# Serialising the Pool fills, replacing the separator waits with semaphore increments, and widening two Vector scratch buffers in the audio-tower kernel

A Trainium2 kernel in raw Bass, reviewed for correctness before it was run.

## The reference

~~~python
import numpy as np
import jax
import jax.numpy as jnp
def _softmax(x, axis=-1):
    return jax.nn.softmax(x, axis=axis)
def _gelu(x):
    return jax.nn.gelu(x, approximate=True)
def _silu(x):
    return jax.nn.silu(x)
def _sigmoid(x):
    return jax.nn.sigmoid(x)
def _layernorm(x, axis=-1, eps=1e-05):
    m = jnp.mean(x, axis=axis, keepdims=True)
    v = jnp.var(x, axis=axis, keepdims=True)
    return (x - m) / jnp.sqrt(v + eps)
def _scatter_add(tgt, idx, src, axis=0):
    return tgt.at[idx].add(src)
def _segment_sum(src, seg, n):
    return jax.ops.segment_sum(src, seg, n)
kernel_name = 'mk_audio_tower_d1_tok_audfeat512_r4_4482fa'
def setup_inputs(seed: int=0):
    np.random.seed(seed)
    _w = jnp.asarray
    def _rec_inputs():
        import jax
        import jax.numpy as jnp
        _rk = jax.random.key(seed)
        x = -0.000301925 + 1.00003 * jax.random.normal(jax.random.fold_in(_rk, 1), (16, 500, 80), jnp.float32)
        return x
    x = _rec_inputs()
    def _L0_tok_setup():
        import jax, jax.numpy as jnp
        import numpy as np
        B, T, F_IN = (128, 500, 80)
        F_OUT = 128
        K = 5
        DIL = 1
        EPS = 1e-05
        key = jax.random.key(seed)
        k1, k2, k3 = jax.random.split(key, 3)
        x = jax.random.normal(k1, (B, T, F_IN), dtype=jnp.float32)
        W = jax.random.normal(k2, (F_OUT, K * F_IN), dtype=jnp.float32) * 0.02
        b = jax.random.normal(k3, (F_OUT,), dtype=jnp.float32) * 0.02
        gamma = jnp.ones((F_OUT,), dtype=jnp.float32)
        beta = jnp.zeros((F_OUT,), dtype=jnp.float32)
        return {'x': x, 'W': W, 'b': b, 'gamma': gamma, 'beta': beta}
    _L0_tok_all = _L0_tok_setup()
    _L0_tok_in = {k: v for k, v in _L0_tok_all.items() if k in ('W', 'b', 'gamma', 'beta')}
    del _L0_tok_all
    def _L0_attn_setup():
        import jax, jax.numpy as jnp
        import numpy as np
        B, S, D, H, E = (8, 256, 128, 8, 64)
        key = jax.random.key(seed)
        k0, k1, k2, k3, k4 = jax.random.split(key, 5)
        x = jax.random.normal(k0, (B, S, D), dtype=jnp.float32)
        Wq = jax.random.normal(k1, (H, D, E), dtype=jnp.float32) * 0.05
        Wk = jax.random.normal(k2, (H, D, E), dtype=jnp.float32) * 0.05
        Wv = jax.random.normal(k3, (H, D, D), dtype=jnp.float32) * 0.05
        Wlt = jax.random.normal(k4, (H * D, D), dtype=jnp.float32) * 0.05
        return {'x': x, 'Wq': Wq, 'Wk': Wk, 'Wv': Wv, 'Wlt': Wlt}
    _L0_attn_all = _L0_attn_setup()
    _L0_attn_in = {k: v for k, v in _L0_attn_all.items() if k in ('Wq', 'Wk', 'Wv', 'Wlt')}
    del _L0_attn_all
    def _L0_ffn_setup():
        import jax, jax.numpy as jnp
        import numpy as np
        B, S, D, H, E = (4, 512, 128, 8, 8)
        FF = 4 * D
        HD = D // H
        EPS = 1e-05
        def _layernorm(x, g, b):
            mu = jnp.mean(x, axis=-1, keepdims=True)
            var = jnp.mean((x - mu) ** 2, axis=-1, keepdims=True)
            return (x - mu) * jax.lax.rsqrt(var + EPS) * g + b
        key = jax.random.key(seed)
        ks = jax.random.split(key, 16)
        s = 0.02
        return {'x': jax.random.normal(ks[0], (B, S, D), dtype=jnp.float32), 'ln1_g': jnp.ones((D,), jnp.float32), 'ln1_b': jnp.zeros((D,), jnp.float32), 'Wq': jax.random.normal(ks[1], (D, D), jnp.float32) * s, 'bq': jnp.zeros((D,), jnp.float32), 'Wk': jax.random.normal(ks[2], (D, D), jnp.float32) * s, 'bk': jnp.zeros((D,), jnp.float32), 'Wv': jax.random.normal(ks[3], (D, D), jnp.float32) * s, 'bv': jnp.zeros((D,), jnp.float32), 'Wo': jax.random.normal(ks[4], (D, D), jnp.float32) * s, 'bo': jnp.zeros((D,), jnp.float32), 'gate_W': jax.random.normal(ks[5], (D, E), jnp.float32) * s, 'gate_b': jnp.zeros((E,), jnp.float32), 'W1': jax.random.normal(ks[6], (E, D, FF), jnp.float32) * s, 'b1': jnp.zeros((E, FF), jnp.float32), 'W2': jax.random.normal(ks[7], (E, FF, D), jnp.float32) * s, 'b2': jnp.zeros((E, D), jnp.float32)}
    _L0_ffn_all = _L0_ffn_setup()
    _L0_ffn_in = {k: v for k, v in _L0_ffn_all.items() if k in ('ln1_g', 'ln1_b', 'Wq', 'bq', 'Wk', 'bk', 'Wv', 'bv', 'Wo', 'bo', 'gate_W', 'gate_b', 'W1', 'b1', 'W2', 'b2')}
    del _L0_ffn_all
    return {'x': x, 'L0_tok_W': _L0_tok_in['W'], 'L0_tok_b': _L0_tok_in['b'], 'L0_tok_gamma': _L0_tok_in['gamma'], 'L0_tok_beta': _L0_tok_in['beta'], 'L0_attn_Wq': _L0_attn_in['Wq'], 'L0_attn_Wk': _L0_attn_in['Wk'], 'L0_attn_Wv': _L0_attn_in['Wv'], 'L0_attn_Wlt': _L0_attn_in['Wlt'], 'L0_ffn_ln1_g': _L0_ffn_in['ln1_g'], 'L0_ffn_ln1_b': _L0_ffn_in['ln1_b'], 'L0_ffn_Wq': _L0_ffn_in['Wq'], 'L0_ffn_bq': _L0_ffn_in['bq'], 'L0_ffn_Wk': _L0_ffn_in['Wk'], 'L0_ffn_bk': _L0_ffn_in['bk'], 'L0_ffn_Wv': _L0_ffn_in['Wv'], 'L0_ffn_bv': _L0_ffn_in['bv'], 'L0_ffn_Wo': _L0_ffn_in['Wo'], 'L0_ffn_bo': _L0_ffn_in['bo'], 'L0_ffn_gate_W': _L0_ffn_in['gate_W'], 'L0_ffn_gate_b': _L0_ffn_in['gate_b'], 'L0_ffn_W1': _L0_ffn_in['W1'], 'L0_ffn_b1': _L0_ffn_in['b1'], 'L0_ffn_W2': _L0_ffn_in['W2'], 'L0_ffn_b2': _L0_ffn_in['b2']}
def reference(x, L0_tok_W, L0_tok_b, L0_tok_gamma, L0_tok_beta, L0_attn_Wq, L0_attn_Wk, L0_attn_Wv, L0_attn_Wlt, L0_ffn_ln1_g, L0_ffn_ln1_b, L0_ffn_Wq, L0_ffn_bq, L0_ffn_Wk, L0_ffn_bk, L0_ffn_Wv, L0_ffn_bv, L0_ffn_Wo, L0_ffn_bo, L0_ffn_gate_W, L0_ffn_gate_b, L0_ffn_W1, L0_ffn_b1, L0_ffn_W2, L0_ffn_b2):
    import jax
    import jax.numpy as jnp
    def _L0_tok_ref(x, W, b, gamma, beta):
        import jax, jax.numpy as jnp
        import numpy as np
        B, T, F_IN = (128, 500, 80)
        F_OUT = 128
        K = 5
        DIL = 1
        EPS = 1e-05
        Tp = T - DIL * (K - 1)
        frames = jnp.stack([x[:, i * DIL:i * DIL + Tp, :] for i in range(K)], axis=2)
        Wk = W.reshape(F_OUT, K, F_IN)
        y = jnp.einsum('btkf,okf->bto', frames, Wk) + b
        y = jax.nn.relu(y)
        mean = jnp.mean(y, axis=(0, 1))
        var = jnp.var(y, axis=(0, 1))
        y = (y - mean) * jax.lax.rsqrt(var + EPS) * gamma + beta
        return y
    def _L0_attn_ref(x, Wq, Wk, Wv, Wlt):
        import jax, jax.numpy as jnp
        import numpy as np
        B, S, D, H, E = (8, 256, 128, 8, 64)
        b, s, d = x.shape
        h, _, e = Wq.shape
        q = jnp.einsum('bsd,hde->bhse', x, Wq)
        k = jnp.einsum('bsd,hde->bhse', x, Wk)
        v = jnp.einsum('bsd,hdf->bhsf', x, Wv)
        s_a = jnp.einsum('bhie,bhje->bhij', k, q) / e
        attn = jax.nn.softmax(s_a, axis=-1)
        ax = jnp.einsum('bhtf,bhit->bhfi', v, attn)
        a_x = ax.transpose(0, 2, 1, 3).reshape(b, d, h * s)
        a_flat = a_x.reshape(-1, h * d)
        out = a_flat @ Wlt
        return out.reshape(b, s, d)
    def _L0_ffn_ref(x, ln1_g, ln1_b, Wq, bq, Wk, bk, Wv, bv, Wo, bo, gate_W, gate_b, W1, b1, W2, b2):
        import jax, jax.numpy as jnp
        import numpy as np
        B, S, D, H, E = (4, 512, 128, 8, 8)
        FF = 4 * D
        HD = D // H
        EPS = 1e-05
        def _layernorm(x, g, b):
            mu = jnp.mean(x, axis=-1, keepdims=True)
            var = jnp.mean((x - mu) ** 2, axis=-1, keepdims=True)
            return (x - mu) * jax.lax.rsqrt(var + EPS) * g + b
        b, s, d = x.shape
        q = (x @ Wq + bq).reshape(b, s, H, HD)
        k = (x @ Wk + bk).reshape(b, s, H, HD)
        v = (x @ Wv + bv).reshape(b, s, H, HD)
        scores = jnp.einsum('bqhd,bkhd->bhqk', q, k) / jnp.sqrt(jnp.float32(HD))
        attn = jax.nn.softmax(scores, axis=-1)
        o = jnp.einsum('bhqk,bkhd->bqhd', attn, v).reshape(b, s, d) @ Wo + bo
        h = _layernorm(x + o, ln1_g, ln1_b)
        t = h.reshape(b * s, d)
        probs = jax.nn.softmax(t @ gate_W + gate_b, axis=-1)
        idx = jnp.argmax(probs, axis=-1)
        gw = jnp.max(probs, axis=-1)
        hid = jax.nn.gelu(jnp.einsum('nd,edf->enf', t, W1) + b1[:, None, :])
        out_all = jnp.einsum('enf,efd->end', hid, W2) + b2[:, None, :]
        onehot = jax.nn.one_hot(idx, E, dtype=t.dtype)
        out = jnp.einsum('ne,end->nd', onehot, out_all)
        out = out * gw[:, None]
        return out.reshape(b, s, d)
    h = _L0_tok_ref(x, L0_tok_W, L0_tok_b, L0_tok_gamma, L0_tok_beta)
    h = h + _L0_attn_ref(_layernorm(h, axis=-1), L0_attn_Wq, L0_attn_Wk, L0_attn_Wv, L0_attn_Wlt)
    h = h + _L0_ffn_ref(_layernorm(h, axis=-1), L0_ffn_ln1_g, L0_ffn_ln1_b, L0_ffn_Wq, L0_ffn_bq, L0_ffn_Wk, L0_ffn_bk, L0_ffn_Wv, L0_ffn_bv, L0_ffn_Wo, L0_ffn_bo, L0_ffn_gate_W, L0_ffn_gate_b, L0_ffn_W1, L0_ffn_b1, L0_ffn_W2, L0_ffn_b2)
    return h
_drawn_inputs = setup_inputs
def setup_inputs(seed=0):
    import zlib
    import numpy as np
    out = dict(_drawn_inputs(seed))
    spreads = {'L0_tok_gamma': (1.0, 0.2),
     'L0_tok_beta': (0.0, 0.1),
     'L0_ffn_ln1_g': (1.0, 0.6),
     'L0_ffn_ln1_b': (0.0, 0.8),
     'L0_ffn_bq': (0.0, 0.8),
     'L0_ffn_bk': (0.0, 0.8),
     'L0_ffn_bv': (0.0, 0.8),
     'L0_ffn_bo': (0.0, 0.8),
     'L0_ffn_gate_b': (0.0, 0.518),
     'L0_ffn_b1': (0.0, 0.8),
     'L0_ffn_b2': (0.0, 0.487)}
    factors = {'L0_attn_Wq': 8.0,
     'L0_attn_Wk': 8.0,
     'L0_ffn_Wq': 8.0,
     'L0_ffn_Wk': 8.0,
     'L0_ffn_Wv': 8.0,
     'L0_ffn_Wo': 8.0,
     'L0_ffn_gate_W': 3.186,
     'L0_ffn_W1': 5.835,
     'L0_ffn_W2': 5.301}
    for name, (base, spread) in spreads.items():
        noise = np.random.default_rng([zlib.crc32(name.encode()), seed]).standard_normal(out[name].shape)
        drawn = base * np.exp(spread * noise) if base else spread * noise
        out[name] = jnp.asarray(drawn.astype(out[name].dtype))
    for name, factor in factors.items():
        out[name] = (out[name] * factor).astype(out[name].dtype)
    return out
~~~

## The kernel before

This version failed with a data race:

~~~text
RaceCondition: Serialization hazard (Pool instruction with Q7 core 4 writing SBUF partitions 64-79 then Pool instruction with Q7 core 0 writing SBUF partitions 64-79): the earlier instruction is Pool instruction #5 and engine Pool is only synchronized with Pool instructions through #4 when the current instruction issues; two Q7 cores both reading, or both writing, the same 16 SBUF partitions at the same time can corrupt data and hang the Pool engine (seen on trn2 hardware). Make the Pool engine wait for the earlier instruction's completion before it issues the current one.
Earlier instruction:
I-2674 :  PL Memset wait:S[z1_kept]>=16 out=[dt.float32@val_set+128:[[4128, 124], [129, 32]]] mode=Const constant=1065353216 
Current instruction:
I-2675 :  PL Memset out=[dt.float32@yb_set+31744:[[496, 32], [1, 496]]] mode=Const constant=1065353216  update:S[ones_set]++1
~~~

Parts that the change does not touch are left out, as marked.

~~~python
from contextlib import ExitStack
import concourse.bass as bass
import numpy as np
from concourse import mybir
ALU = mybir.AluOpType
ACT = mybir.ActivationFunctionType
AX = mybir.AxisListType
F32 = mybir.dt.float32
F32R = mybir.dt.float32r
I32 = mybir.dt.int32
B, T, FIN, D, TAPS = 16, 500, 80, 128, 5
S = T - TAPS + 1
NT = 4
R = S // NT
H1, E1 = 8, 64
H2, E2 = 8, 16
G2 = H2 // 4
NE, FF = 8, 512
NC = FF // 128
SEG = H1 * S // 128
EPS = 1e-5
RSQRT_SEED = float(0x5F3759DF)
PADW = 640
C_ID, C_BLK, C_MHI, C_MLO, C_ONE4, C_REV = 0, 128, 624, 625, 626, 632
C_END = C_REV + NT * NE
A_WQ, A_WK, A_WV, A_WLT = 0, 1024, 2048, 3072
A_END = 4096
P_WQ, P_WK, P_WV, P_WO, P_GW = 0, 256, 512, 640, 768
P_BQ, P_BK = 776, 778
P_END = 780
Q_BV, Q_BO, Q_G, Q_BETA, Q_GB, Q_B2 = 0, 128, 256, 384, 512, 520
Q_END = Q_B2 + NE * D
N_W, N_B, N_GAMMA, N_BETA = 0, TAPS * D, TAPS * D + 1, TAPS * D + 2
N_END = TAPS * D + 3
M_W1, M_W2, M_B1 = 0, NE * FF, 2 * NE * FF
M_END = 2 * NE * FF + NE * NC
def offset(h):
    return (h * S) % 128
def pieces(h):
# ... lines 40 to 43 left out
class Steps:
    def __init__(self, eng, sem):
        self.eng, self.sem, self.before, self.n = eng, sem, 0, 0
    def loop(self, i, per):
        self.outer, self.per = self.n, per
        self.before, self.n = i * per + self.outer, 0
    def end(self, trips):
        assert self.n == self.per, (self.n, self.per)
        self.before, self.n = 0, self.outer + trips * self.per
    def did(self, ins):
        ins.then_inc(self.sem, 1)
        self.n += 1
    def wait(self):
        self.eng.wait_ge(self.sem, self.before + self.n)
def tower(nc, xt, conv_w, att1_w, att2_w, rows_w, moe_w, consts, out):
    with ExitStack() as whole:
        def sem(name):
            return whole.enter_context(nc.semaphore(name))
        def sb(name, shape, dt=F32, ctx=whole):
            return ctx.enter_context(nc.sbuf_tensor(name, shape, dt))
        def psum(name, shape):
            return whole.enter_context(nc.psum_tensor(name, shape, F32))
# ... lines 66 to 90 left out
        early.close()
        a1 = ExitStack()
        w_hi = sb("w_hi", [128, A_WLT], F32R, ctx=a1)
        w_lo = sb("w_lo", [128, A_WLT], F32R, ctx=a1)
        wlt = sb("wlt", [128, H1, D], ctx=a1)
        z_hi = sb("z_hi", [128, S], F32R, ctx=a1)
        z_lo = sb("z_lo", [128, S], F32R, ctx=a1)
        xa = sb("xa", [128, S], F32R, ctx=a1)
        xb = sb("xb", [128, S], F32R, ctx=a1)
        ya = sb("ya", [128, S], F32R, ctx=a1)
        yb = sb("yb", [128, S], F32R, ctx=a1)
        val = sb("val", [R, NT, H1, D + 1], ctx=a1)
        prob = [sb(f"prob{i}", [R, NT, PADW], ctx=a1) for i in range(2)]
        mixed = sb("mixed", [128, D * SEG], ctx=a1)
        raw = mixed[:, 0:A_WLT]
        rden = sb("rden", [128, 3], ctx=a1)
        a1.close()
        a2 = ExitStack()
        w2a = sb("w2a", [128, P_END], ctx=a2)
        v_hi = sb("v_hi", [128, P_WV], F32R, ctx=a2)
        v_lo = sb("v_lo", [128, P_WV], F32R, ctx=a2)
        zc = sb("zc", [128, S], ctx=a2)
        zc_hi = sb("zc_hi", [128, S], F32R, ctx=a2)
        zc_lo = sb("zc_lo", [128, S], F32R, ctx=a2)
        q_hi = sb("q_hi", [128, S], F32R, ctx=a2)
# ... lines 116 to 119 left out
        kb = [sb(f"kb{i}", [128, S], F32R, ctx=a2) for i in range(2)]
        qa = [sb(f"qa{i}", [128, S], F32R, ctx=a2) for i in range(4)]
        qb = [sb(f"qb{i}", [128, S], F32R, ctx=a2) for i in range(4)]
        val2 = sb("val2", [R, NT, H2, 32], ctx=a2)
        prob2 = [sb(f"prob2_{i}", [R, NT, S], ctx=a2) for i in range(4)]
        o4 = sb("o4", [128, S], ctx=a2)
        rden2 = sb("rden2", [R, NT * 4], ctx=a2)
        o_tok = sb("o_tok", [R, NT, D], ctx=a2)
        o_feat = sb("o_feat", [128, S], ctx=a2)
        u = sb("u", [R, NT, D], ctx=a2)
        tc = sb("tc", [128, S], ctx=a2)
        lg = sb("lg", [R, NT, NE], ctx=a2)
        lmax = sb("lmax", [R, NT], ctx=a2)
        lexp = sb("lexp", [R, NT, NE], ctx=a2)
        lden = sb("lden", [R, NT], ctx=a2)
        pick = sb("pick", [R, NT, NE], ctx=a2)
        a2.close()
        a3 = ExitStack()
        hid = [sb(f"hid{i}", [128, NC, S], ctx=a3) for i in range(2)]
        acc = [sb(f"acc{i}", [R, NT, D], ctx=a3) for i in range(2)]
        term = sb("term", [R, NT, D], ctx=a3)
        gb_now = sb("gb_now", [R, NT, NE], ctx=a3)
        a3.close()
        sc = psum("sc", [128, NT, 512])
        px = psum("px", [128, 512])
        py = psum("py", [128, 512])
        po = [psum("po0", [128, 512]), psum("po1", [128, 512])]
        def tiles(bank, w=D):
            return bank[0:R, 0:NT * w].rearrange("p (t n) -> p t n", t=NT)
        d_x = [sem(f"d_x{i}") for i in range(4)]
        d_cw, d_cst, d_a1, d_a2, d_rows, d_moe = (sem(n) for n in ("d_cw", "d_cst", "d_a1", "d_a2", "d_rows", "d_moe"))
        d_out = [sem("d_out0"), sem("d_out1")]
        dve_step = sem("dve_step")
        pool_step = sem("pool_step")
        conv_done, relu_done, stats_done, bn_ready = (sem(n) for n in ("conv_done", "relu_done", "stats_done", "bn_ready"))
        bn_applied, h1_turned, h1_kept, z1_ready, z1_turned, z1_kept = (sem(n) for n in (
            "bn_applied", "h1_turned", "h1_kept", "z1_ready", "z1_turned", "z1_kept"))
        w1_split, ones_set = sem("w1_split"), sem("ones_set")
        z_split, x_made, y_made, x_hi, y_hi, x_lo, y_lo = (sem(n) for n in (
            "z_split", "x_made", "y_made", "x_hi", "y_hi", "x_lo", "y_lo"))
        v_made, v_kept, s_made, max_done, max_turned, max_kept, st_made, exp_done = (sem(n) for n in (
            "v_made", "v_kept", "s_made", "max_done", "max_turned", "max_kept", "st_made", "exp_done"))
        pads_zero, seg_made, seg_kept, head_mixed, lt_made, h2_kept, z2_ready, z2_turned, z2_kept = (sem(n) for n in (
            "pads_zero", "seg_made", "seg_kept", "head_mixed", "lt_made", "h2_kept", "z2_ready", "z2_turned", "z2_kept"))
        w2_split, zc_split, q_made, k_made, q_hi_done, k_hi_done, q_mixed, k_mixed = (sem(n) for n in (
            "w2_split", "zc_split", "q_made", "k_made", "q_hi_done", "k_hi_done", "q_mixed", "k_mixed"))
        qab_done, v2_made, v2_kept, s2_made, max2_done, max2_turned, max2_kept = (sem(n) for n in (
            "qab_done", "v2_made", "v2_kept", "s2_made", "max2_done", "max2_turned", "max2_kept"))
        st2_made, exp2_done, o4_made, o4_kept, o4_turned, o_tok_done, of_turned, of_kept = (sem(n) for n in (
            "st2_made", "exp2_done", "o4_made", "o4_kept", "o4_turned", "o_tok_done", "of_turned", "of_kept"))
        wo_made, t_ready, t_turned, t_kept, lg_made, lsub_done, lexp_done, gates_kept, zeroed = (sem(n) for n in (
            "wo_made", "t_ready", "t_turned", "t_kept", "lg_made", "lsub_done", "lexp_done", "gates_kept", "zeroed"))
        hid_made, gelu_done, y_moe_made, y_moe_used, acc_done = (sem(n) for n in (
            "hid_made", "gelu_done", "y_moe_made", "y_moe_used", "acc_done"))
        def apart(eng):
            eng.wait_ge(d_cst, 16)
        def feat_b(b):
            return feat[:, bass.ds(b * S, S)]
        NSEG_GROUPS = (SEG + 2) // 3
        A_PART, B_PART = 3, 4
        xw = w_hi[:, :].rearrange("p (w h n) -> p w h n", w=3, h=H1)
        xwl = w_lo[:, :].rearrange("p (w h n) -> p w h n", w=3, h=H1)
        def groups_in(h, a, b):
            return [w // 3 for w, _, _, last in pieces(h)[a:b] if last and (w % 3 == 2 or w == SEG - 1)]
        out_v = out.rearrange("b (t p) d -> p (b t) d", p=R)
        block = whole.enter_context(nc.Block())
        @block.sync
        def _(sp):
            sp.dma_start(cw[:, :], conv_w).then_inc(d_cw, 16)
            for i in range(4):
                n = B * T // 4
                sp.dma_start(xin[:, i * n:(i + 1) * n], xt[:, i * n:(i + 1) * n]).then_inc(d_x[i], 16)
            sp.dma_start(cst[:, :], consts).then_inc(d_cst, 16)
            sp.dma_start(rows[:, :], rows_w).then_inc(d_rows, 16)
            sp.dma_start(moe[:, :], moe_w).then_inc(d_moe, 16)
# ... lines 195 to 199 left out
            with sp.Fori(0, B // 2) as i:
                for k in range(2):
                    sp.wait_ge(acc_done, i * 2 + k + 1)
                    sp.dma_start(out_v[:, bass.ds((i * 2 + k) * NT, NT), :], acc[k][:, :, :]).then_inc(d_out[k], 16)
            sp.wait_ge(d_out[0], 16 * B // 2)
            sp.wait_ge(d_out[1], 16 * B // 2)
        @block.tensor
        def _(pe):
# ... lines 208 to 210 left out
            with pe.Fori(0, B // 2) as i:
                for k in range(2):
# ... lines 213 to 218 left out
                    mm.then_inc(conv_done, 1)
            pe.wait_ge(d_cst, 16)
            with pe.Fori(0, B) as b:
                pe.wait_ge(bn_applied, b + 1)
                pe.wait_ge(h1_kept, b)
                for t in range(NT):
                    mm = pe.transpose(tiles(px)[:, t, :], h1f[:, t * R:(t + 1) * R], ident)
                mm.then_inc(h1_turned, 1)
                pe.wait_ge(z1_ready, b + 1)
# ... lines 228 to 231 left out
            pe.wait_ge(w1_split, 2)
            pe.wait_ge(ones_set, 1)
            def split_product(dst, lhs_hi, lhs_lo, rhs_hi, rhs_lo):
                pe.matmul(dst, lhs_hi, rhs_lo, start=True, stop=False)
                pe.matmul(dst, lhs_lo, rhs_hi, start=False, stop=False)
# ... lines 237 to 240 left out
            def values(b, i):
# ... lines 242 to 245 left out
                tok = slice(t * R, (t + 1) * R)
                split_product(po[i % 2][0:R, :], z_hi[:, tok], z_lo[:, tok], w_hi[:, w], w_lo[:, w]).then_inc(v_made, 1)
            def maxima(b, h):
                pe.wait_ge(x_hi, b * H1 + h + 1)
# ... lines 250 to 258 left out
            def scores(b, h):
# ... lines 260 to 265 left out
                mm.then_inc(st_made, 1)
            def mix(b, h, first, last):
                todo = pieces(h)
                for w, col, opens, closes in todo[first:last]:
# ... lines 270 to 277 left out
            with pe.Fori(0, B) as b:
# ... lines 279 to 290 left out
                for h in range(1, H1):
                    maxima(b, h)
                    pe.wait_ge(pads_zero, b * H1 + h)
                    pe.wait_ge(v_kept, b * 8 + 8)
                    mix(b, h - 1, 0, A_PART)
# ... lines 296 to 301 left out
                pe.wait_ge(exp_done, (b + 1) * H1)
                pe.wait_ge(pads_zero, (b + 1) * H1)
                mix(b, H1 - 1, 0, 9)
                pe.wait_ge(seg_kept, (b + 1) * NSEG_GROUPS)
# ... lines 306 to 315 left out
            pe.wait_ge(w2_split, 2)
            pe.wait_ge(zeroed, 10)
            with pe.Fori(0, B) as b:
                pe.wait_ge(zc_split, b + 1)
# ... lines 320 to 325 left out
                for g in range(G2):
# ... lines 327 to 356 left out
                    for t in range(NT):
                        for j in range(4):
                            mm = pe.matmul(po[0][32 * j:32 * j + 32, 0:S], val2[:, t, 4 * g + j, :], prob2[j][:, t, :],
                                           start=t == 0, stop=t == NT - 1, tile_position=(0, 32 * j))
                    mm.then_inc(o4_made, 1)
                    pe.wait_ge(o4_kept, b * G2 + g + 1)
                    for t in range(NT):
                        mm = pe.transpose(tiles(px)[:, t, :], o4[:, t * R:(t + 1) * R], ident)
                    mm.then_inc(o4_turned, 1)
                pe.wait_ge(o_tok_done, b * G2 + G2)
                for t in range(NT):
                    mm = pe.transpose(py[:, t * R:(t + 1) * R], o_tok[:, t, :], ident[0:R, 0:R])
                mm.then_inc(of_turned, 1)
                pe.wait_ge(of_kept, b + 1)
                for t in range(NT):
                    tok = slice(t * R, (t + 1) * R)
                    pe.matmul(tiles(px)[:, t, :], zc[:, tok], ident, start=True, stop=False)
                    mm = pe.matmul(tiles(px)[:, t, :], o_feat[:, tok], w2a[:, P_WO:P_WO + D], start=False, stop=True)
                mm.then_inc(wo_made, 1)
                pe.wait_ge(t_ready, b + 1)
# ... lines 377 to 380 left out
                for t in range(NT):
                    mm = pe.matmul(tiles(px, NE)[:, t, :], tc[:, t * R:(t + 1) * R], w2a[:, P_GW:P_GW + NE],
                                   start=True, stop=True)
                mm.then_inc(lg_made, 1)
# ... lines 385 to 392 left out
            def down(b, e):
                pe.wait_ge(gelu_done, (b * NE + e + 1) * NC)
                if e >= 2:
                    pe.wait_ge(y_moe_used, b * NE + e - 1)
                else:
                    pe.wait_ge(y_moe_used, b * NE)
                for t in range(NT):
                    for c in range(NC):
                        mm = pe.matmul(tiles(po[e % 2])[:, t, :], hid[e % 2][:, c, t * R:(t + 1) * R], w2[:, e, c, :],
                                       start=c == 0, stop=c == NC - 1)
                mm.then_inc(y_moe_made, 1)
            with pe.Fori(0, B) as b:
                up(b, 0)
                for e in range(1, NE):
                    up(b, e)
                    down(b, e - 1)
                down(b, NE - 1)
        @block.scalar
        def _(act):
            act.wait_ge(d_cw, 16)
            with act.Fori(0, B // 2) as i:
                for k, bank in enumerate((px, py)):
                    act.wait_ge(conv_done, i * 2 + k + 1)
                    act.activation(feat_b(i * 2 + k), bank[:, 0:S], ACT.Relu, bias=cw[:, N_B:N_B + 1]).then_inc(relu_done, 1)
            act.wait_ge(bn_ready, 1)
            with act.Fori(0, B) as b:
                act.wait_ge(h1_turned, b)
                act.activation(h1f[:, :], feat_b(b), ACT.Identity, bias=bn_s[:, 3:4], scale=bn_s[:, 2:3]).then_inc(bn_applied, 1)
                apart(act)
                act.wait_ge(h1_turned, b + 1)
                act.copy(resid[:, bass.ds(b, 1), :].rearrange("p a n -> p (a n)"), px[0:R, :]).then_inc(h1_kept, 1)
                apart(act)
                act.wait_ge(z1_turned, b + 1)
                act.copy(feat_b(b), py[:, 0:S]).then_inc(z1_kept, 1)
            def high_parts(b, h):
                act.wait_ge(x_made, b * H1 + h + 1)
                act.copy(xb[:, :], px[:, 0:S])
                act.copy(xa[0:E1, :], px[0:E1, 0:S]).then_inc(x_hi, 1)
                act.wait_ge(y_made, b * H1 + h + 1)
                act.copy(ya[:, :], py[:, 0:S]).then_inc(y_hi, 1)
            with act.Fori(0, B) as b:
                high_parts(b, 0)
                for i in range(8):
                    act.wait_ge(v_made, b * 8 + i + 1)
                    t, half = i % NT, i // NT
                    act.copy(val[:, t, 4 * half:4 * half + 4, 0:D],
                             po[i % 2][0:R, :].rearrange("p (h n) -> p h n", h=4)).then_inc(v_kept, 1)
                for h in range(H1):
                    act.wait_ge(st_made, b * H1 + h + 1)
                    act.activation(prob[h % 2][:, :, offset(h):offset(h) + S], sc[0:R, :, 0:S], ACT.Exp,
                                   scale=1.0 / E1).then_inc(exp_done, 1)
                    if h < H1 - 1:
                        high_parts(b, h + 1)
                apart(act)
                act.wait_ge(z2_turned, b + 1)
                act.copy(feat_b(b), py[:, 0:S]).then_inc(z2_kept, 1)
            act.wait_ge(d_a2, 16)
            act.wait_ge(zeroed, 10)
            with act.Fori(0, B) as b:
                for g in range(G2):
                    act.wait_ge(q_made, b * G2 + g + 1)
                    act.activation(q_hi[:, :], px[:, 0:S], ACT.Identity, bias=w2a[:, P_BQ + g:P_BQ + g + 1]).then_inc(q_hi_done, 1)
                    act.wait_ge(k_made, b * G2 + g + 1)
                    act.activation(ka[g][:, :], py[:, 0:S], ACT.Identity, bias=w2a[:, P_BK + g:P_BK + g + 1]).then_inc(k_hi_done, 1)
                    act.wait_ge(q_hi_done, b * G2 + g + 1)
                    act.wait_ge(q_mixed, b * G2 + g + 1)
                    for j in range(4):
                        rows_j = slice(32 * j, 32 * j + 32)
                        act.copy(qb[j][rows_j, :], q_hi[rows_j, :].bitcast(F32))
                        act.copy(qa[j][rows_j, :], q_mix[rows_j, :].bitcast(F32)).then_inc(qab_done, 1)
                    for j in range(4):
                        act.wait_ge(st2_made, b * H2 + 4 * g + j + 1)
                        act.activation(prob2[j][:, :, :], sc[0:R, :, 0:S], ACT.Exp, scale=float(E2) ** -0.5).then_inc(exp2_done, 1)
                    act.wait_ge(o4_made, b * G2 + g + 1)
                    act.copy(o4[:, :], po[0][:, 0:S]).then_inc(o4_kept, 1)
                act.wait_ge(of_turned, b + 1)
                act.copy(o_feat[:, :], py[:, 0:S]).then_inc(of_kept, 1)
                apart(act)
                act.wait_ge(t_turned, b + 1)
                act.copy(feat_b(b), py[:, 0:S])
                act.copy(tc[:, :], py[:, 0:S]).then_inc(t_kept, 1)
                act.wait_ge(lsub_done, b + 1)
                act.activation(lexp[:, :, :], lg[:, :, :], ACT.Exp).then_inc(lexp_done, 1)
            b1 = moe[:, M_B1:M_END]
            act.wait_ge(d_moe, 16)
            with act.Fori(0, B) as b:
                for e in range(NE):
                    if e >= 2:
                        act.wait_ge(y_moe_made, b * NE + e - 1)
# ... lines 482 to 486 left out
        def _(dve):
            step = Steps(dve, dve_step)
            def rsqrt(out_, var, scratch, v):
                step.did(dve.tensor_scalar(v, var, EPS, None, ALU.add))
                step.wait()
                step.did(dve.tensor_scalar(out_.bitcast(I32), v.bitcast(I32), -0.5, RSQRT_SEED, ALU.mult, ALU.add))
                step.wait()
                for _ in range(3):
                    step.did(dve.scalar_tensor_tensor(out=scratch, in0=out_, scalar=-0.5, in1=out_, op0=ALU.mult, op1=ALU.mult))
                    step.wait()
                    step.did(dve.tensor_tensor(scratch, scratch, v, ALU.mult))
                    step.wait()
                    step.did(dve.scalar_tensor_tensor(out=out_, in0=scratch, scalar=1.5, in1=out_, op0=ALU.add, op1=ALU.mult))
                    step.wait()
            def layer_norm(src):
                apart(dve)
                for t in range(NT):
                    st = dve.bn_stats(ln_st[:, t, :], src[:, t, :])
                step.did(st)
                apart(dve)
                step.wait()
                for t in range(NT):
                    st = dve.bn_aggr(ln_mv[:, t, :], ln_st[:, t, :])
                step.did(st)
                step.wait()
                rsqrt(ln_r[0:R, :], ln_mv[:, :, 1], ln_t[0:R, :], ln_v[0:R, :])
                for t in range(NT):
                    last = dve.tensor_scalar(ln_out[:, t, :], src[:, t, :], ln_mv[:, t, 0:1], ln_r[0:R, t:t + 1],
                                             ALU.subtract, ALU.mult)
                return last
            LN_STEPS = 13
            with dve.Fori(0, B) as b:
                apart(dve)
                dve.wait_ge(relu_done, b + 1)
                dve.bn_stats(bn_st[:, bass.ds(b, 1), :].rearrange("p a n -> p (a n)"), feat_b(b)).then_inc(stats_done, 1)
            dve.wait_ge(stats_done, B)
            step.did(dve.bn_aggr(bn_mv[:, :], bn_st[:, :, :]))
            step.wait()
            rsqrt(bn_s[:, 0:1], bn_mv[:, 1:2], bn_s[:, 1:2], ln_v[:, 0:1])
            dve.wait_ge(d_cw, 16)
            step.did(dve.tensor_tensor(bn_s[:, 2:3], bn_s[:, 0:1], cw[:, N_GAMMA:N_GAMMA + 1], ALU.mult))
            step.wait()
            step.did(dve.tensor_tensor(bn_s[:, 1:2], bn_s[:, 2:3], bn_mv[:, 0:1], ALU.mult))
            step.wait()
            dve.tensor_tensor(bn_s[:, 3:4], cw[:, N_BETA:N_BETA + 1], bn_s[:, 1:2], ALU.subtract).then_inc(bn_ready, 1)
            with dve.Fori(0, B) as b:
                step.loop(b, LN_STEPS)
                dve.wait_ge(h1_kept, b + 1)
                dve.wait_ge(z1_turned, b)
                layer_norm(resid[:, bass.ds(b, 1), :].rearrange("p a (t n) -> p (a t) n", t=NT)).then_inc(z1_ready, 1)
                step.end(B)
            dve.wait_ge(d_a1, 32)
            step.did(dve.tensor_copy(w_hi[:, :], raw))
            step.wait()
            dve.tensor_tensor(w_lo[:, :], raw, w_hi[:, :].bitcast(F32), ALU.subtract).then_inc(w1_split, 2)
            def low_parts(b, h):
                dve.wait_ge(x_hi, b * H1 + h + 1)
                dve.tensor_tensor(xa[E1:128, :], px[E1:128, 0:S], xb[E1:128, :].bitcast(F32), ALU.subtract).then_inc(x_lo, 1)
                dve.wait_ge(y_hi, b * H1 + h + 1)
                dve.tensor_tensor(yb[0:E1, :], py[0:E1, 0:S], ya[0:E1, :].bitcast(F32), ALU.subtract).then_inc(y_lo, 1)
            def keep_group(b, q):
                n = min(3, SEG - 3 * q)
                src = po[q % 2][:, 0:n * (D + 1)].rearrange("p (j n) -> p j n", j=n)
                dve.wait_ge(seg_made, b * NSEG_GROUPS + q + 1)
                step.did(dve.reciprocal(rden[:, 0:n], src[:, :, D]))
                step.wait()
                dst = mixed[:, :].rearrange("p (f w) -> p w f", w=SEG)[:, 3 * q:3 * q + n, :]
                dve.tensor_tensor(dst, src[:, :, 0:D], rden[:, 0:n].unsqueeze(2).broadcast_to([128, n, D]),
                                  ALU.mult).then_inc(seg_kept, 1)
            def keep_max(rows_, bank, dst, b_h, turned, kept):
                dve.wait_ge(turned, b_h + 1)
                dve.tensor_tensor(dst[rows_, :].rearrange("p (t n) -> p t n", t=NT),
                                  bank[rows_, 0:R].unsqueeze(1).broadcast_to([NT, NT, R]),
                                  cst[rows_, C_BLK:C_BLK + S].rearrange("p (t n) -> p t n", t=NT),
                                  ALU.mult).then_inc(kept, 1)
            with dve.Fori(0, B) as b:
                step.loop(b, 1 + NSEG_GROUPS + LN_STEPS)
                step.did(dve.tensor_copy(z_hi[:, :], feat_b(b)))
                step.wait()
                dve.tensor_tensor(z_lo[:, :], feat_b(b), z_hi[:, :].bitcast(F32), ALU.subtract).then_inc(z_split, 1)
                low_parts(b, 0)
# ... lines 568 to 582 left out
                dve.wait_ge(lt_made, b + 1)
                dve.tensor_tensor(rb, rb, px[0:R, :], ALU.add).then_inc(h2_kept, 1)
                dve.wait_ge(h2_kept, b + 1)
                layer_norm(resid[:, bass.ds(b, 1), :].rearrange("p a (t n) -> p (a t) n", t=NT)).then_inc(z2_ready, 1)
                step.end(B)
            dve.wait_ge(d_a2, 16)
            dve.wait_ge(d_rows, 16)
            step.did(dve.tensor_copy(v_hi[:, :], w2a[:, 0:P_WV]))
            step.wait()
            dve.tensor_tensor(v_lo[:, :], w2a[:, 0:P_WV], v_hi[:, :].bitcast(F32), ALU.subtract).then_inc(w2_split, 2)
            dve.wait_ge(zeroed, 10)
            def row(c, n=D):
                return rows[:, c:c + n].unsqueeze(1).broadcast_to([R, NT, n])
            with dve.Fori(0, B) as b:
                step.loop(b, 1 + 4 * G2 + 1 + LN_STEPS + 2 + 6)
                dve.tensor_copy(zc[:, :], feat_b(b))
                step.did(dve.tensor_copy(zc_hi[:, :], feat_b(b)))
                step.wait()
                dve.tensor_tensor(zc_lo[:, :], feat_b(b), zc_hi[:, :].bitcast(F32), ALU.subtract).then_inc(zc_split, 1)
                dve.wait_ge(v2_made, b + 1)
                dve.tensor_tensor(val2[:, :, :, 0:E2],
                                  tiles(po[1]).rearrange("p t (h n) -> p t h n", h=H2),
                                  rows[:, Q_BV:Q_BV + D].rearrange("p (h n) -> p h n", h=H2).unsqueeze(1).broadcast_to([R, NT, H2, E2]),
                                  ALU.add).then_inc(v2_kept, 1)
                for g in range(G2):
                    dve.wait_ge(q_hi_done, b * G2 + g + 1)
# ... lines 609 to 611 left out
                    step.did(dve.scalar_tensor_tensor(out=k_lo[:, :], in0=py[:, 0:S], scalar=w2a[:, P_BK + g:P_BK + g + 1],
                                                      in1=ka[g][:, :].bitcast(F32), op0=ALU.add, op1=ALU.subtract))
                    step.wait()
                    step.did(dve.tensor_scalar(q_lo[:, :], q_lo[:, :], mask_lo, None, ALU.mult))
                    dve.tensor_scalar(kb[g][:, :], k_lo[:, :], mask_lo, ones4, ALU.mult, ALU.add).then_inc(k_mixed, 1)
                    step.wait()
                    dve.scalar_tensor_tensor(out=q_mix[:, :], in0=q_hi[:, :].bitcast(F32), scalar=mask_hi, in1=q_lo[:, :],
                                             op0=ALU.mult, op1=ALU.add).then_inc(q_mixed, 1)
                    for j in range(4):
                        n = b * H2 + 4 * g + j
                        dve.wait_ge(s2_made, n + 1)
                        dve.tensor_reduce(mx[:, :], sc[0:R, :, 0:S], AX.X, ALU.max).then_inc(max2_done, 1)
                        keep_max(slice(32 * j, 32 * j + NT), po[1], qb[j], n, max2_turned, max2_kept)
                    dve.wait_ge(o4_turned, b * G2 + g + 1)
                    o_in = tiles(px).rearrange("p t (j n) -> p t j n", j=4)
                    step.did(dve.reciprocal(rden2[:, :].rearrange("p (t j) -> p t j", t=NT), o_in[:, :, :, E2]))
                    step.wait()
                    dve.tensor_tensor(o_tok[:, :, 64 * g:64 * (g + 1)].rearrange("p t (j n) -> p t j n", j=4),
                                      o_in[:, :, :, 0:E2],
                                      rden2[:, :].rearrange("p (t j) -> p t j", t=NT).unsqueeze(3).broadcast_to([R, NT, 4, E2]),
                                      ALU.mult).then_inc(o_tok_done, 1)
                dve.wait_ge(wo_made, b + 1)
                step.did(dve.tensor_tensor(u[:, :, :], tiles(px), row(Q_BO), ALU.add))
                step.wait()
                step.did(layer_norm(u))
                step.wait()
                step.did(dve.tensor_tensor(ln_out[:, :, :], ln_out[:, :, :], row(Q_G), ALU.mult))
                step.wait()
                dve.tensor_tensor(ln_out[:, :, :], ln_out[:, :, :], row(Q_BETA), ALU.add).then_inc(t_ready, 1)
                dve.wait_ge(lg_made, b + 1)
                step.did(dve.tensor_tensor(lg[:, :, :], tiles(px, NE), row(Q_GB, NE), ALU.add))
                step.wait()
                step.did(dve.tensor_reduce(lmax[:, :], lg[:, :, :], AX.X, ALU.max))
                step.wait()
                many = lambda a: a.unsqueeze(2).broadcast_to([R, NT, NE])
                rev = cst[0:R, C_REV:C_REV + NT * NE].rearrange("p (t n) -> p t n", t=NT)
                dve.tensor_tensor(lg[:, :, :], lg[:, :, :], many(lmax[:, :]), ALU.subtract).then_inc(lsub_done, 1)
                dve.wait_ge(lsub_done, b + 1)
                step.did(dve.scalar_tensor_tensor(out=pick[:, :, :], in0=lg[:, :, :], scalar=0.0, in1=rev, op0=ALU.is_equal, op1=ALU.mult))
                step.wait()
                step.did(dve.tensor_reduce(lmax[:, :], pick[:, :, :], AX.X, ALU.max))
                dve.wait_ge(lexp_done, b + 1)
                step.did(dve.tensor_reduce(lden[:, :], lexp[:, :, :], AX.X, ALU.add))
                step.wait()
                dve.tensor_tensor(pick[:, :, :], pick[:, :, :], many(lmax[:, :]), ALU.is_equal)
                step.did(dve.reciprocal(lden[:, :], lden[:, :]))
                step.wait()
                dve.tensor_tensor(gates_b[:, bass.ds(b, 1), :].rearrange("p a (t n) -> p (a t) n", t=NT), pick[:, :, :],
                                  many(lden[:, :]), ALU.mult).then_inc(gates_kept, 1)
                step.end(B)
            dve.wait_ge(gates_kept, B)
            with dve.Fori(0, B // 2) as i:
                step.loop(i, 2 * 2 * NE)
                for k in range(2):
                    b = i * 2 + k
                    step.did(dve.tensor_copy(gb_now[:, :, :], gates_b[:, bass.ds(b, 1), :].rearrange("p a (t n) -> p (a t) n", t=NT)))
                    dve.wait_ge(d_out[k], i * 16)
                    for e in range(NE):
                        dve.wait_ge(y_moe_made, b * NE + e + 1)
                        dve.tensor_tensor(term[:, :, :], tiles(po[e % 2]), row(Q_B2 + e * D), ALU.add).then_inc(y_moe_used, 1)
                        dve.wait_ge(y_moe_used, b * NE + e + 1)
                        step.wait()
                        step.did(dve.tensor_tensor(term[:, :, :], term[:, :, :],
                                                   gb_now[:, :, e:e + 1].broadcast_to([R, NT, D]), ALU.mult))
                        step.wait()
                        if e == 0:
                            other = resid[:, bass.ds(b, 1), :].rearrange("p a (t n) -> p (a t) n", t=NT)
                        else:
                            other = acc[k][:, :, :]
                        last = dve.tensor_tensor(acc[k][:, :, :], other, term[:, :, :], ALU.add)
                        if e == NE - 1:
                            last.then_inc(acc_done, 1)
                        else:
                            step.did(last)
                step.end(B // 2)
        @block.gpsimd
        def _(pool):
            pool.wait_ge(z1_kept, B)
            pool.memset(val[:, :, :, D:D + 1], 1.0)
            pool.memset(yb[E1:E1 + 32, :].bitcast(F32), 1.0).then_inc(ones_set, 1)
            with pool.Fori(0, B) as b:
                for h in range(H1):
                    if h < 2:
                        pool.wait_ge(lt_made, b)
                    else:
                        apart(pool)
                        pool.wait_ge(max_turned, b * H1 + h + 1)
                    if offset(h):
                        last = pool.memset(prob[h % 2][:, :, 0:offset(h)], 0.0)
                    end = offset(h) + S
                    top = (end + 127) // 128 * 128
                    if top > end:
                        last = pool.memset(prob[h % 2][:, :, end:top], 0.0)
                    last.then_inc(pads_zero, 1)
            pool.wait_ge(z2_kept, B)
            for j in range(4):
                pool.memset(qa[j][:, :].bitcast(F32), 0.0).then_inc(zeroed, 1)
                pool.memset(qb[j][:, :].bitcast(F32), 0.0).then_inc(zeroed, 1)
            pool.memset(o_tok[:, :, :], 0.0).then_inc(zeroed, 1)
            pool.memset(val2[:, :, :, E2:32], 1.0).then_inc(zeroed, 1)
_IN = ("xt", "conv_w", "att1_w", "att2_w", "rows_w", "moe_w", "consts")
def kernel(**inputs):
    import concourse.bacc as _bacc
    from concourse.bass_utils import run_bass_kernel_spmd as _run
    a = {k: np.asarray(v) for k, v in inputs.items()}
    f32 = np.float32
    def wide(w, n):
        full = np.zeros((128, w.shape[1]), f32)
        full[:n] = w
# ... lines 721 to 733 left out
    arrays["att2_w"] = np.concatenate([
        a["L0_ffn_Wq"][:, cols.reshape(-1)], a["L0_ffn_Wk"][:, cols.reshape(-1)], a["L0_ffn_Wv"], a["L0_ffn_Wo"],
        a["L0_ffn_gate_W"], a["L0_ffn_bq"][cols].T, a["L0_ffn_bk"][cols].T], axis=1)
    arrays["rows_w"] = np.ascontiguousarray(np.broadcast_to(np.concatenate([
        a["L0_ffn_bv"], a["L0_ffn_bo"], a["L0_ffn_ln1_g"], a["L0_ffn_ln1_b"], a["L0_ffn_gate_b"],
        a["L0_ffn_b2"].reshape(-1)]), (R, Q_END)))
# ... lines 740 to 751 left out
    consts[:, C_REV:C_END] = np.tile(NE - np.arange(NE), NT)
# ... lines 753 to 755 left out
    args = [nc.dram_tensor(f"in_{k}", arrays[f"in_{k}"].shape, F32, kind="ExternalInput").ap() for k in _IN]
    o = nc.dram_tensor("out", (B, S, D), F32, kind="ExternalOutput").ap()
# ... lines 758 to 761 left out
~~~

## The change

The change makes every Pool memset wait for the completion of the Pool memset before it, through `pool_step`, because consecutive Pool instructions can put different Q7 cores on the same partitions. Readiness of the fills is then announced by separate increments of `ones_set`, `pads_zero` and `zeroed`, issued after that wait. The redundant `apart` waits become `hold`, a real increment between a wait and the instruction behind it. `rden` gets one slot per segment group and `term` two buffers, so that the Vector engine does not overwrite scratch that its previous instruction may still read.

~~~diff
--- before.py
+++ after.py
@@ -102,9 +102,9 @@
         val = sb("val", [R, NT, H1, D + 1], ctx=a1)
         prob = [sb(f"prob{i}", [R, NT, PADW], ctx=a1) for i in range(2)]
         mixed = sb("mixed", [128, D * SEG], ctx=a1)
         raw = mixed[:, 0:A_WLT]
-        rden = sb("rden", [128, 3], ctx=a1)
+        rden = sb("rden", [128, (SEG + 2) // 3, 3], ctx=a1)
         a1.close()
         a2 = ExitStack()
         w2a = sb("w2a", [128, P_END], ctx=a2)
         v_hi = sb("v_hi", [128, P_WV], F32R, ctx=a2)
@@ -136,9 +136,9 @@
         a2.close()
         a3 = ExitStack()
         hid = [sb(f"hid{i}", [128, NC, S], ctx=a3) for i in range(2)]
         acc = [sb(f"acc{i}", [R, NT, D], ctx=a3) for i in range(2)]
-        term = sb("term", [R, NT, D], ctx=a3)
+        term = [sb(f"term{i}", [R, NT, D], ctx=a3) for i in range(2)]
         gb_now = sb("gb_now", [R, NT, NE], ctx=a3)
         a3.close()
         sc = psum("sc", [128, NT, 512])
         px = psum("px", [128, 512])
@@ -149,8 +149,9 @@
         d_x = [sem(f"d_x{i}") for i in range(4)]
         d_cw, d_cst, d_a1, d_a2, d_rows, d_moe = (sem(n) for n in ("d_cw", "d_cst", "d_a1", "d_a2", "d_rows", "d_moe"))
         d_out = [sem("d_out0"), sem("d_out1")]
         dve_step = sem("dve_step")
+        held = sem("held")
         pool_step = sem("pool_step")
         conv_done, relu_done, stats_done, bn_ready = (sem(n) for n in ("conv_done", "relu_done", "stats_done", "bn_ready"))
         bn_applied, h1_turned, h1_kept, z1_ready, z1_turned, z1_kept = (sem(n) for n in (
             "bn_applied", "h1_turned", "h1_kept", "z1_ready", "z1_turned", "z1_kept"))
@@ -170,10 +171,10 @@
         wo_made, t_ready, t_turned, t_kept, lg_made, lsub_done, lexp_done, gates_kept, zeroed = (sem(n) for n in (
             "wo_made", "t_ready", "t_turned", "t_kept", "lg_made", "lsub_done", "lexp_done", "gates_kept", "zeroed"))
         hid_made, gelu_done, y_moe_made, y_moe_used, acc_done = (sem(n) for n in (
             "hid_made", "gelu_done", "y_moe_made", "y_moe_used", "acc_done"))
-        def apart(eng):
-            eng.wait_ge(d_cst, 16)
+        def hold(eng):
+            eng.sem_inc(held, 1)
         def feat_b(b):
             return feat[:, bass.ds(b * S, S)]
         NSEG_GROUPS = (SEG + 2) // 3
         A_PART, B_PART = 3, 4
@@ -409,21 +410,22 @@
                 down(b, NE - 1)
         @block.scalar
         def _(act):
             act.wait_ge(d_cw, 16)
+            act.wait_ge(d_cst, 16)
             with act.Fori(0, B // 2) as i:
                 for k, bank in enumerate((px, py)):
                     act.wait_ge(conv_done, i * 2 + k + 1)
                     act.activation(feat_b(i * 2 + k), bank[:, 0:S], ACT.Relu, bias=cw[:, N_B:N_B + 1]).then_inc(relu_done, 1)
             act.wait_ge(bn_ready, 1)
             with act.Fori(0, B) as b:
                 act.wait_ge(h1_turned, b)
                 act.activation(h1f[:, :], feat_b(b), ACT.Identity, bias=bn_s[:, 3:4], scale=bn_s[:, 2:3]).then_inc(bn_applied, 1)
-                apart(act)
                 act.wait_ge(h1_turned, b + 1)
+                hold(act)
                 act.copy(resid[:, bass.ds(b, 1), :].rearrange("p a n -> p (a n)"), px[0:R, :]).then_inc(h1_kept, 1)
-                apart(act)
                 act.wait_ge(z1_turned, b + 1)
+                hold(act)
                 act.copy(feat_b(b), py[:, 0:S]).then_inc(z1_kept, 1)
             def high_parts(b, h):
                 act.wait_ge(x_made, b * H1 + h + 1)
                 act.copy(xb[:, :], px[:, 0:S])
@@ -442,10 +444,10 @@
                     act.activation(prob[h % 2][:, :, offset(h):offset(h) + S], sc[0:R, :, 0:S], ACT.Exp,
                                    scale=1.0 / E1).then_inc(exp_done, 1)
                     if h < H1 - 1:
                         high_parts(b, h + 1)
-                apart(act)
                 act.wait_ge(z2_turned, b + 1)
+                hold(act)
                 act.copy(feat_b(b), py[:, 0:S]).then_inc(z2_kept, 1)
             act.wait_ge(d_a2, 16)
             act.wait_ge(zeroed, 10)
             with act.Fori(0, B) as b:
@@ -466,10 +468,10 @@
                     act.wait_ge(o4_made, b * G2 + g + 1)
                     act.copy(o4[:, :], po[0][:, 0:S]).then_inc(o4_kept, 1)
                 act.wait_ge(of_turned, b + 1)
                 act.copy(o_feat[:, :], py[:, 0:S]).then_inc(of_kept, 1)
-                apart(act)
                 act.wait_ge(t_turned, b + 1)
+                hold(act)
                 act.copy(feat_b(b), py[:, 0:S])
                 act.copy(tc[:, :], py[:, 0:S]).then_inc(t_kept, 1)
                 act.wait_ge(lsub_done, b + 1)
                 act.activation(lexp[:, :, :], lg[:, :, :], ACT.Exp).then_inc(lexp_done, 1)
@@ -498,14 +500,14 @@
                     step.wait()
                     step.did(dve.scalar_tensor_tensor(out=out_, in0=scratch, scalar=1.5, in1=out_, op0=ALU.add, op1=ALU.mult))
                     step.wait()
             def layer_norm(src):
-                apart(dve)
+                hold(dve)
                 for t in range(NT):
                     st = dve.bn_stats(ln_st[:, t, :], src[:, t, :])
                 step.did(st)
-                apart(dve)
-                step.wait()
+                step.wait()
+                hold(dve)
                 for t in range(NT):
                     st = dve.bn_aggr(ln_mv[:, t, :], ln_st[:, t, :])
                 step.did(st)
                 step.wait()
@@ -514,11 +516,12 @@
                     last = dve.tensor_scalar(ln_out[:, t, :], src[:, t, :], ln_mv[:, t, 0:1], ln_r[0:R, t:t + 1],
                                              ALU.subtract, ALU.mult)
                 return last
             LN_STEPS = 13
+            dve.wait_ge(d_cst, 16)
             with dve.Fori(0, B) as b:
-                apart(dve)
                 dve.wait_ge(relu_done, b + 1)
+                hold(dve)
                 dve.bn_stats(bn_st[:, bass.ds(b, 1), :].rearrange("p a n -> p (a n)"), feat_b(b)).then_inc(stats_done, 1)
             dve.wait_ge(stats_done, B)
             step.did(dve.bn_aggr(bn_mv[:, :], bn_st[:, :, :]))
             step.wait()
@@ -547,12 +550,12 @@
             def keep_group(b, q):
                 n = min(3, SEG - 3 * q)
                 src = po[q % 2][:, 0:n * (D + 1)].rearrange("p (j n) -> p j n", j=n)
                 dve.wait_ge(seg_made, b * NSEG_GROUPS + q + 1)
-                step.did(dve.reciprocal(rden[:, 0:n], src[:, :, D]))
+                step.did(dve.reciprocal(rden[:, q, 0:n], src[:, :, D]))
                 step.wait()
                 dst = mixed[:, :].rearrange("p (f w) -> p w f", w=SEG)[:, 3 * q:3 * q + n, :]
-                dve.tensor_tensor(dst, src[:, :, 0:D], rden[:, 0:n].unsqueeze(2).broadcast_to([128, n, D]),
+                dve.tensor_tensor(dst, src[:, :, 0:D], rden[:, q, 0:n].unsqueeze(2).broadcast_to([128, n, D]),
                                   ALU.mult).then_inc(seg_kept, 1)
             def keep_max(rows_, bank, dst, b_h, turned, kept):
                 dve.wait_ge(turned, b_h + 1)
                 dve.tensor_tensor(dst[rows_, :].rearrange("p (t n) -> p t n", t=NT),
@@ -667,49 +670,59 @@
                     step.did(dve.tensor_copy(gb_now[:, :, :], gates_b[:, bass.ds(b, 1), :].rearrange("p a (t n) -> p (a t) n", t=NT)))
                     dve.wait_ge(d_out[k], i * 16)
                     for e in range(NE):
                         dve.wait_ge(y_moe_made, b * NE + e + 1)
-                        dve.tensor_tensor(term[:, :, :], tiles(po[e % 2]), row(Q_B2 + e * D), ALU.add).then_inc(y_moe_used, 1)
+                        dve.tensor_tensor(term[e % 2][:, :, :], tiles(po[e % 2]), row(Q_B2 + e * D), ALU.add).then_inc(y_moe_used, 1)
                         dve.wait_ge(y_moe_used, b * NE + e + 1)
                         step.wait()
-                        step.did(dve.tensor_tensor(term[:, :, :], term[:, :, :],
+                        step.did(dve.tensor_tensor(term[e % 2][:, :, :], term[e % 2][:, :, :],
                                                    gb_now[:, :, e:e + 1].broadcast_to([R, NT, D]), ALU.mult))
                         step.wait()
                         if e == 0:
                             other = resid[:, bass.ds(b, 1), :].rearrange("p a (t n) -> p (a t) n", t=NT)
                         else:
                             other = acc[k][:, :, :]
-                        last = dve.tensor_tensor(acc[k][:, :, :], other, term[:, :, :], ALU.add)
+                        last = dve.tensor_tensor(acc[k][:, :, :], other, term[e % 2][:, :, :], ALU.add)
                         if e == NE - 1:
                             last.then_inc(acc_done, 1)
                         else:
                             step.did(last)
                 step.end(B // 2)
         @block.gpsimd
         def _(pool):
+            step = Steps(pool, pool_step)
+            def fill(dst, value):
+                step.wait()
+                hold(pool)
+                step.did(pool.memset(dst, value))
             pool.wait_ge(z1_kept, B)
-            pool.memset(val[:, :, :, D:D + 1], 1.0)
-            pool.memset(yb[E1:E1 + 32, :].bitcast(F32), 1.0).then_inc(ones_set, 1)
+            fill(yb[E1:E1 + 32, :].bitcast(F32), 1.0)
+            fill(val[:, :, :, D:D + 1], 1.0)
+            step.wait()
+            pool.sem_inc(ones_set, 1)
+            pads = [[(0, offset(h)), (offset(h) + S, (offset(h) + S + 127) // 128 * 128)] for h in range(H1)]
             with pool.Fori(0, B) as b:
+                step.loop(b, sum(hi > lo for h in range(H1) for lo, hi in pads[h]))
                 for h in range(H1):
                     if h < 2:
                         pool.wait_ge(lt_made, b)
                     else:
-                        apart(pool)
                         pool.wait_ge(max_turned, b * H1 + h + 1)
-                    if offset(h):
-                        last = pool.memset(prob[h % 2][:, :, 0:offset(h)], 0.0)
-                    end = offset(h) + S
-                    top = (end + 127) // 128 * 128
-                    if top > end:
-                        last = pool.memset(prob[h % 2][:, :, end:top], 0.0)
-                    last.then_inc(pads_zero, 1)
+                    hold(pool)
+                    for lo, hi in pads[h]:
+                        if hi > lo:
+                            fill(prob[h % 2][:, :, lo:hi], 0.0)
+                    step.wait()
+                    pool.sem_inc(pads_zero, 1)
+                step.end(B)
             pool.wait_ge(z2_kept, B)
             for j in range(4):
-                pool.memset(qa[j][:, :].bitcast(F32), 0.0).then_inc(zeroed, 1)
-                pool.memset(qb[j][:, :].bitcast(F32), 0.0).then_inc(zeroed, 1)
-            pool.memset(o_tok[:, :, :], 0.0).then_inc(zeroed, 1)
-            pool.memset(val2[:, :, :, E2:32], 1.0).then_inc(zeroed, 1)
+                fill(qa[j][:, :].bitcast(F32), 0.0)
+                fill(qb[j][:, :].bitcast(F32), 0.0)
+            fill(o_tok[:, :, :], 0.0)
+            fill(val2[:, :, :, E2:32], 1.0)
+            step.wait()
+            pool.sem_inc(zeroed, 10)
 _IN = ("xt", "conv_w", "att1_w", "att2_w", "rows_w", "moe_w", "consts")
 def kernel(**inputs):
     import concourse.bacc as _bacc
     from concourse.bass_utils import run_bass_kernel_spmd as _run
~~~

## The check

The check is the build for the chip, then a run in the instruction-level simulator with its race detector on. The run must end, and the outputs must be finite and agree with the reference within bounds. The ways it can end:

A. it passes
B. a data race: two accesses to the same memory (SBUF, PSUM or DRAM) that nothing orders, a PSUM bank conflict among them
C. a semaphore race: a wait that different increments can meet, or an increment or clear that is not ordered with a wait and can change what the wait sees
D. deadlock or hang: instructions wait on each other for ever, whether the build finds the cycle, the simulator stops, or the run times out
E. NaN or inf turns up in an output or on the way
F. wrong values: finite, but they differ from the reference by more than the check allows
G. a read of memory that was never written or still holds another tile's data, or an access out of bounds
H. the build refuses the kernel: no space, an operand or instruction that the hardware rules do not allow, or a check of the builder such as low-precision accumulation
I. the chip stops the program with an error

## The review, before the run

**Pool against Pool.** The reported hazard was `val` followed by `yb` with nothing between them. Every memset now goes through `fill`, which runs `step.wait()` before `step.did(pool.memset(dst, value))`. Only Pool increments `pool_step`, and only Pool waits on it. The Trainium skill's GPSIMD Engine Reference asks for such a wait on the earlier instruction's semaphore where a Pool instruction reads partitions that a different core wrote in the preceding one.

**Counts of `pool_step`.** Two fills precede the loop, so `outer` is 2. With S = 496 the offsets are 0, 112, 96, 80, 64, 48, 32, 16. Head 0 has only the tail pad 496–512. Heads 1–6 have two pads each. Head 7 ends at 512 and has only the front pad. That gives 1 + 12 + 1 = 14 per trip, and the `sum(hi > lo ...)` uses the same condition as the fills, so the assertion in `end` holds. After 16 trips the base is 2 + 224 = 226, and ten more fills reach 236. The first wait is for 0 and is met at once.

**Readiness signals.** A bare increment does not prove that earlier engine work has finished, but `step.wait()` stands before each one.
- `ones_set` gets 1, and PE waits for 1.
- `pads_zero` gets 1 per head, 8 per trip, matching `b * H1 + h` and `(b + 1) * H1`.
- `zeroed` gets 10 at once after all ten fills, and all readers wait for 10.

**Pads in `prob`.** For h ≥ 2, Pool waits for `max_turned` of head h. PE produces that after its mix of head h−2, the last reader of the buffer. For h < 2 it waits for `lt_made >= b`. ACT's exp over an old pad follows `st_made`, and PE had already waited for `pads_zero`. There is no cycle: `max_turned` of head h precedes the mix that needs the pads of head h.

**`held`.** ACT, DVE and Pool all increment it and nothing waits on it, so no wait can be met by the wrong increment. The total is 64 + 112 + 364 = 540, below what `dve_step` already reaches.

**Removed `apart` waits.** The constants are still ordered: DVE and ACT each wait `d_cst >= 16` once at the top. SP issues that load without depending on them. Pool does not read `cst`.

**`layer_norm`.** `step.wait()` still separates `bn_stats` from `bn_aggr`. `hold` adds no counted step, so `LN_STEPS = 13` stands.

**`rden`.** SEG = 31 gives 11 groups, and q runs 0–10. `rden[:, q, 0:n]` is [128, n], as the reciprocal and the broadcast need. Reuse in the next trip is behind many step waits. The tensor grows from 12 to 132 bytes per partition at the end of the a1 overlay. My estimate, with the hidden allocations guessed, is about 209 KB in all, below the roughly 208 KiB (212,992 bytes) in the Trainium skill's SBUF — State Buffer page.

**`term`.** `term[e % 2]` is written again at e+2. By then the step wait at e+1 has covered the add of e. The add of e = 7 increments `acc_done` instead, but later Vector instructions are waited on before `term[1]` is reused. There are 16 steps per k, hence 32 per trip. `gb_now` moves 2 KiB within the a3 overlay, onto phase-three operands last read before `wo_made`, which DVE has waited for.

**`acc`.** Its reuse waits on `d_out[k] >= i * 16`, and only one store per buffer is in flight.

**PSUM.** ACT and DVE reads of `px` and `py` are ordered by `x_hi` and `y_hi`, and `y_moe_used` guards `po`. No new bank access appears.

**Numerics.** The fill values and arithmetic are unchanged. Filling `yb` before `val` is harmless, because both precede `ones_set`.

**Least trust.** The earlier run stopped at the start of phase two. The attention, gating and expert phases therefore have no evidence of a clean race check behind them, and parts of their code are not shown. The shown Vector and ACT chains are waited on consistently. Routing by argmax leaves some risk of wrong values.

Chances: A 0.63, B 0.14, C 0.05, D 0.03, E 0.02, F 0.07, G 0.02, H 0.03, I 0.01.

Forecast: A

## The result

The version passed the check.

## Why

**Pool fills.** The earlier run stopped on two Pool memsets with nothing between them: the fill of `val`, then the fill of `yb`. The message names core 4 for partitions 64–79 in the first and core 0 for the same partitions in the second. `yb[E1:E1 + 32, :]` starts at partition 64 and `val` starts at partition 0, so the start partitions differ.

Now `fill` runs `step.wait()` before `step.did(pool.memset(dst, value))`, so each memset is issued only after the one before it has completed. Swapping `val` and `yb` alone would have left the pair unordered. A wait for that pair only, in the old order, would have left `yb` followed by the first `prob` pad. That pad also starts at partition 0, and `pool.wait_ge(lt_made, b)` is met at once when b is 0. By the same rule it looks like the same hazard, but it was not run.

**Readiness signals.** `pool.sem_inc(ones_set, 1)`, `pool.sem_inc(pads_zero, 1)` and `pool.sem_inc(zeroed, 10)` are separate from the memsets. What makes them safe is the `step.wait()` directly before each. Without it, PE could be released while a fill is still writing. Not run.

**Counts.** Two fills come before the loop and 14 in each trip: one for head 0, two each for heads 1 to 6, one for head 7. The base after the loop is 2 + 16 × 14 = 226, and ten more fills reach 236. The size of `step.loop` uses the same `hi > lo` test as the fills. Counting heads instead of pads would have given 8, and `assert self.n == self.per` would have stopped the build. PE waits for eight `pads_zero` increments per trip, and Pool makes eight. Readers of `zeroed` wait for 10, and ten arrive together.

**No cycle.** In PE's loop `maxima(b, h)` stands before `pe.wait_ge(pads_zero, b * H1 + h)`, which needs only the pads of heads up to h−1. Pool's own wait is on `lt_made` for heads 0 and 1 and on `max_turned` of head h for h ≥ 2. Most lines inside `maxima` are left out; the completed run shows that no deadlock arose.

**The `hold` increments.** Three engines increment `held` and nothing waits on it, so it can neither release a wait early nor block one. The constants stay ordered by one `wait_ge(d_cst, 16)` at the top of both the Scalar and the Vector program.

**Vector scratch.** Before, in the lines shown, `keep_group` could overwrite `rden` while the previous group's multiply had no wait behind it, and `term` was rewritten with no counted wait on the preceding add. Now each group has its own `rden[:, q, 0:n]`. `term[e % 2]` comes round only two experts later, for experts 0 to 6 after a `step.wait()` that covers the add. The add of expert 7 increments `acc_done` instead, and the counted waits before `term[1]` is reused are on later Vector instructions. The MoE count still fits: 1 copy, 8 multiplies and 7 counted adds make 16 per `k`, or 32 per trip.

**What the evidence does not settle.** The earlier run ended at its first hazard, so it does not show whether `rden`, `term` or `hold` cured anything. No run tried them separately. The pass shows only that the whole set is clean, fits in SBUF and gives values within bounds.

## On a chip

No run on a chip is shown. For the Pool fix, the Trainium skill's GPSIMD Engine Reference supports the wait: an instruction completes only when all eight cores are done and its writes have landed. Nothing shown settles whether the rest of the kernel, such as the argmax routing under the chip's own activation tables, stays within bounds there.

## The review in hindsight

The forecast was right. The deciding step was the pairing of `step.wait()` with every memset inside `fill`, together with the remark that a bare increment does not prove completion and that a `step.wait()` stands before each one. Counting 14 fills per trip then ruled out a wrong loop size, which `assert self.n == self.per` would have turned into a stopped build.

One step was weak, and the review marked it as an estimate. The space estimate of "about 209 KB" rests on guessed allocations and sits within a few kilobytes of the limit of about 208 KiB, so it could not decide the question. The build decided it.

The remark that the later phases had no clean race check behind them was fair. It described a gap in the evidence, and the pass has now filled it.

## What to carry to other kernels

When a race report names one pair of instructions, look for every other pair of the same kind before rerunning: here the fill of `yb` starts at partition 64 and its neighbours on both sides, `val` and the first `prob` pad, start at partition 0. Ordering all Pool memsets covers both pairs. If a signal is moved from the producing instruction to a separate increment, check that a wait on the producer's completion or an explicit drain stands before it. When counted waits are added inside a loop, recount the steps per trip with real numbers and derive the count from the same condition that emits the work.
